# A change to a kernel

A Trainium2 kernel in raw Bass. Each change is traced through the code before it is run; then its result is given, and at the end why.

## The inputs

From the reference program:

~~~python
kernel_name = 'mk_adj_resnorm_d1_adj_512_ba9077'
_drawn_inputs = setup_inputs
def setup_inputs(seed: int = 0):
    np.random.seed(seed)
    _w = jnp.asarray
    def _rec_inputs():
        import jax
        import jax.numpy as jnp
        _gk = jax.random.key(seed)
        x = 7.22e-05 + 1 * jax.random.normal(jax.random.fold_in(_gk, 1), (128, 64, 512), jnp.float32)
        _a = jax.random.bernoulli(jax.random.fold_in(_gk, 2), 0.125, (64, 64))
        _a = jnp.logical_or(_a, jnp.swapaxes(_a, -1, -2))
        _a = jnp.logical_or(_a, jnp.eye(64, dtype=bool))
        adj = _a.astype(jnp.int32)
        return x, adj
    x, adj = _rec_inputs()
    def _L0_gnn_setup():
        import jax, jax.numpy as jnp
        import numpy as np
        LEAKY_ALPHA = 0.01
        NEG_INF = -1000000000.0
        LN_EPS = 1e-05
        def _gat_heads(x, adj, W, a):
            O = W.shape[-1]
            Wh = jnp.einsum('bnf,hfo->bhno', x, W)
            f1 = jnp.einsum('bhno,ho->bhn', Wh, a[:, :O])
            f2 = jnp.einsum('bhno,ho->bhn', Wh, a[:, O:])
            e = f1[:, :, :, None] + f2[:, :, None, :]
            e = jnp.where(e > 0, e, LEAKY_ALPHA * e)
            e = jnp.where(adj[None, None] > 0, e, NEG_INF)
            attn = jax.nn.softmax(e, axis=-1)
            return jnp.einsum('bhnm,bhmo->bhno', attn, Wh)
        key = jax.random.key(seed)
        ks = jax.random.split(key, 10)
        B, N, F_in, F_hid, H, F_out, D_ff = (8, 2048, 512, 512, 4, 512, 512)
        s = 0.05
        return {'enc_inputs': jax.random.normal(ks[0], (B, N, F_in), jnp.float32), 'adj': jax.random.randint(ks[1], (N, N), 0, 2, jnp.int32), 'W_heads': jax.random.normal(ks[2], (H, F_in, F_hid), jnp.float32) * s, 'a_heads': jax.random.normal(ks[3], (H, 2 * F_hid), jnp.float32) * s, 'W_out': jax.random.normal(ks[4], (H * F_hid, F_out), jnp.float32) * s, 'a_out': jax.random.normal(ks[5], (2 * F_out,), jnp.float32) * s, 'w1': jax.random.normal(ks[6], (F_out, D_ff), jnp.float32) * s, 'b1': jnp.zeros((D_ff,), jnp.float32), 'w2': jax.random.normal(ks[7], (D_ff, F_out), jnp.float32) * s, 'b2': jnp.zeros((F_out,), jnp.float32), 'ln_gamma': jnp.ones((F_out,), jnp.float32), 'ln_beta': jnp.zeros((F_out,), jnp.float32)}
    _L0_gnn_all = _L0_gnn_setup()
    _L0_gnn_in = {k: v for k, v in _L0_gnn_all.items() if k in ('W_heads', 'a_heads', 'W_out', 'a_out', 'w1', 'b1', 'w2', 'b2', 'ln_gamma', 'ln_beta', )}
    del _L0_gnn_all
    return {
        "x": x,
        "adj": adj,
        "L0_gnn_W_heads": _L0_gnn_in["W_heads"],
        "L0_gnn_a_heads": _L0_gnn_in["a_heads"],
        "L0_gnn_W_out": _L0_gnn_in["W_out"],
        "L0_gnn_a_out": _L0_gnn_in["a_out"],
        "L0_gnn_w1": _L0_gnn_in["w1"],
        "L0_gnn_b1": _L0_gnn_in["b1"],
        "L0_gnn_w2": _L0_gnn_in["w2"],
        "L0_gnn_b2": _L0_gnn_in["b2"],
        "L0_gnn_ln_gamma": _L0_gnn_in["ln_gamma"],
        "L0_gnn_ln_beta": _L0_gnn_in["ln_beta"],
    }
def setup_inputs(seed=0):
    import zlib
    import numpy as np
    out = dict(_drawn_inputs(seed))
    spreads = {'L0_gnn_b1': (0.0, 0.1),
     'L0_gnn_b2': (0.0, 0.1),
     'L0_gnn_ln_gamma': (1.0, 0.2),
     'L0_gnn_ln_beta': (0.0, 0.1)}
    factors = {}
    for name, (base, spread) in spreads.items():
        noise = np.random.default_rng([zlib.crc32(name.encode()), seed]).standard_normal(out[name].shape)
        drawn = base * np.exp(spread * noise) if base else spread * noise
        out[name] = jnp.asarray(drawn.astype(out[name].dtype))
    for name, factor in factors.items():
        out[name] = (out[name] * factor).astype(out[name].dtype)
    return out
~~~

## The kernel

This version passes the check below. Parts that the changes do not touch are left out, as marked.

~~~python
from contextlib import ExitStack
import numpy as np
def build(nc, x, x_t, adj, w_heads, a_heads, w_out, a_out, w1, b1, w2, b2, gamma, beta, mid, out):
    import concourse.bass as bass
    from concourse import mybir
    F32, F32R = mybir.dt.float32, mybir.dt.float32r
    ALU, ACT = mybir.AluOpType, mybir.ActivationFunctionType
    AX = mybir.AxisListType.X
    P = 128
    N = adj.shape[0]
    NH, F, O = w_heads.shape
    FT = F // P
    OT = O // P
    CB = 4
    CP = CB // 2
    T = CB * N
    CHUNKS = x.shape[0] // T
    TILES = NH * OT
    GQ = FT * CP
    LAG = 3
    RING = LAG + 1
    ALPHA = 0.01
    MASKED, OPEN = -1.0e9, 3.0e38
    DT = w1.shape[1] // P
    EPS = 1e-5
# ... lines 26 to 28 left out
    assert CB == NH and 2 * N == P and T == 256 and F == 512 and O == 512 and CHUNKS % 2 == 0 and CHUNKS > 4
    with ExitStack() as ctx:
        def sb(name, shape, dt=F32):
            return ctx.enter_context(nc.sbuf_tensor(name, shape, dt))
        def sem(name):
            return ctx.enter_context(nc.semaphore(name))
        with nc.sbuf_tensor("wh_raw", [P, NH, FT, O], F32) as wh_raw, \
                nc.sbuf_tensor("wo_raw", [P, TILES, O], F32) as wo_raw:
            pass
        with ExitStack() as feed_forward:
            def sb_ff(name, shape, dt=F32):
                return feed_forward.enter_context(nc.sbuf_tensor(name, shape, dt))
            with nc.sbuf_tensor("w1_raw", [P, FT, DT * P], F32) as w1_raw, \
                    nc.sbuf_tensor("w2_raw", [P, DT, F], F32) as w2_raw:
                pass
            w1_lo, w2_lo = sb_ff("w1_lo", [P, FT, DT * P], F32R), sb_ff("w2_lo", [P, DT, F], F32R)
            hid_hi, hid_lo = sb_ff("hid_hi", [P, DT, T], F32R), sb_ff("hid_lo", [P, DT, T], F32R)
            x_again = sb_ff("x_again", [P, 2, CP, F])
            ob = sb_ff("ob", [P, CP, F])
# ... lines 48 to 60 left out
        x_split = sb("x_split", [P, CB, F], F32R)
        attn_t_hi = sb("attn_t_hi", [P, CP, NH, P], F32R)
        attn_t_lo = sb("attn_t_lo", [P, CP, NH, P], F32R)
        wo_hi = sb("wo_hi", [P, TILES, O], F32R)
        u = sb("u", [P, FT, 2 * NH])
        a_row = sb("a_row", [P, 2, O])
        x_dup = sb("x_dup", [P, F])
        with nc.sbuf_tensor("diag", [P, 2, CP, NH, N], F32R) as diag:
            pass
        attn = sb("attn", [P, CP, NH, 2, N])
        g_hi = sb("g_hi", [P, NH, FT, T], F32R)
        g_lo = sb("g_lo", [P, NH, FT, T], F32R)
        h_full = sb("h_full", [P, 2, T])
        h_hi = sb("h_hi", [P, RING, T], F32R)
        h_lo = sb("h_lo", [P, RING, T], F32R)
        logits = sb("logits", [P, CP, 2 * NH])
        logits2 = sb("logits2", [P, 2, CP])
        attn2 = sb("attn2", [P, CP, N])
        attn2_bd = sb("attn2_bd", [P, CP, P])
        attn2_t_hi = sb("attn2_t_hi", [P, CP, P], F32R)
# ... lines 81 to 99 left out
        with nc.sbuf_tensor("adj_i", [P, N], mybir.dt.int32) as adj_i:
            pass
        limit = sb("limit", [P, N])
        def bank(name):
            return ctx.enter_context(nc.psum_tensor(name, [P, 512], F32))
        t_ps = [[bank(f"t_ps{k}{p}") for p in range(CP)] for k in range(2)]
        h_ps = [bank(f"h_ps{k}") for k in range(2)]
        x_ps = [bank(f"x_ps{k}") for k in range(2)]
        g_banks = h_ps + x_ps
        ot_ps, hid_ps, y_ps = x_ps[0], h_ps, t_ps[CHUNKS % 2]
        adj_in, a_row_in = sem("adj_in"), sem("a_row_in")
        a_heads_in = [sem(f"a_heads_in{h}") for h in range(NH)]
        wh_in = [sem(f"wh_in{h}") for h in range(NH)]
        wo_in = [sem(f"wo_in{k}") for k in range(2)]
        x_in, x_t_in, mid_out = sem("x_in"), sem("x_t_in"), sem("mid_out")
        const_step, const_done, limit_done = sem("const_step"), sem("const_done"), sem("limit_done")
        wh_hi_done, wh_lo_done, u_done = sem("wh_hi_done"), sem("wh_lo_done"), sem("u_done")
        wo_hi_done, wo_lo_done = sem("wo_hi_done"), sem("wo_lo_done")
        x_hi_done, x_lo_done = sem("x_hi_done"), sem("x_lo_done")
        f2_step = sem("f2_step")
        logits_ps, logits_sb = sem("logits_ps"), sem("logits_sb")
        diag_done, spread_ps, scores_done, exps_done = (
            sem("diag_done"), sem("spread_ps"), sem("scores_done"), sem("exps_done"))
        attn_done, attn_t_ps, attn_t_hi_done, attn_t_lo_done = (
            sem("attn_done"), sem("attn_t_ps"), sem("attn_t_hi_done"), sem("attn_t_lo_done"))
        front_step = sem("front_step")
        g_ps, g_hi_done, g_lo_done = sem("g_ps"), sem("g_hi_done"), sem("g_lo_done")
# ... lines 127 to 147 left out
            sem("mean2_done"), sem("std2_done"), sem("res_done"), sem("eps_done"))
        stats_done, inv_done = [sem(f"stats_done{k}") for k in range(2)], [sem(f"inv_done{k}") for k in range(2)]
        scaled, aggr_turn = sem("scaled"), sem("aggr_turn")
        block = ctx.enter_context(nc.Block())
        f2_hi, f2_lo = (s[:, :].rearrange("p (a h) -> p a h", a=CP) for s in (row_max, row_sum))
        attn_flat = attn[:, :, :, :, :].rearrange("p a h d n -> p (a h d n)")
        attn_g = attn[:, :, :, :, :].rearrange("p a h d n -> p (a h) d n")
        scores_g, attn_copy = attn_g[:, :, 0, :], attn_g[:, :, 1, :]
        HALF = TILES // 2
        a_all = wo_raw[:, HALF:HALF + 2 * NH, :]
        HEAD_TILES = NH * FT
        def after(eng, what, count):
            if not isinstance(count, int) or count > 0:
                eng.wait_ge(what, count)
        LAST = CHUNKS - 1
        LAYERS_TILES, LAYERS_PAIRS = CHUNKS * TILES, CHUNKS * CP
        first_of = lambda c: isinstance(c, int) and c == 0
        def chunks(eng, iteration):
            iteration(0, 0, first=True, last=False)
            iteration(1, 1, first=False, last=False)
            with eng.Fori(1, CHUNKS // 2 - 1, 1) as i:
                iteration(i * 2, 0, first=False, last=False)
                iteration(i * 2 + 1, 1, first=False, last=False)
            iteration(CHUNKS - 2, 0, first=False, last=False)
            iteration(CHUNKS - 1, 1, first=False, last=True)
        @block.sync
        def _(sp):
            for half in range(2):
                sp.dma_start(adj_i[half * N:(half + 1) * N, :], adj).then_inc(adj_in, 16)
            def load_wo(k):
                part = slice(k * HALF, (k + 1) * HALF)
                sp.dma_start(wo_raw[:, part, :], w_out.rearrange("(v p) o -> p v o", p=P)[:, part, :])\
                    .then_inc(wo_in[k], 16)
            def load_x(c, b):
                after(sp, x_lo_done, c * CB + b)
                for half in range(2):
                    sp.dma_start(x_dup[half * N:(half + 1) * N, :],
                                 x[bass.ts(c * CB + b, N), :]).then_inc(x_in, 16)
            def load_x_t(c, p):
                if p == 0:
                    after(sp, attn_t_ps, c * CP)
                sp.dma_start(attn_flat[:, p * F:(p + 1) * F], x_t[bass.ts(c * CP + p, P), :])\
                    .then_inc(x_t_in, 16)
            def front(c):
                for p in range(CP):
                    load_x_t(c, p)
                for b in range(CB):
                    load_x(c, b)
            def tail(c):
                for p in range(CP):
                    sp.wait_ge(o_elu, c * CP + p + 1)
                    sp.dma_start(mid[bass.ts(c * CP + p, P), :], o_buf[:, :]).then_inc(mid_out, 16)
            def iteration(c, par, first, last):
                if not last:
                    front(c + 1)
                if last:
                    sp.wait_ge(g_ps, CHUNKS * GQ)
                    load_o(0, 0)
                    load_o(1, 1)
                    sp.wait_ge(h_ps_done, LAST * TILES + 2 * OT)
                    sp.dma_start(w1_raw[:, :, :], w1.rearrange("(a p) d -> p a d", p=P)).then_inc(w_in, 16)
                    sp.dma_start(w2_raw[:, :, :], w2.rearrange("(a p) f -> p a f", p=P)).then_inc(w_in, 16)
                if not first:
                    tail(c - 1)
            def load_o(c, par):
                after(sp, ot_ps_done, (c - 1) * CP)
                after(sp, ob_done, (c - 1) * CP)
                sp.wait_ge(mid_out, (c + 1) * CP * 16)
                sp.dma_start(o_in[:, par, :, :], mid_v[:, bass.ds(c * CP, CP), :]).then_inc(o_load[par], 16)
            def load_x_again(c, par):
                after(sp, xb_done, (c - 1) * CP)
                sp.dma_start(x_again[:, par, :, :], x_v[:, bass.ds(c * CP, CP), :]).then_inc(x_load[par], 16)
            def save(c):
                for p in range(CP):
                    sp.wait_ge(res_done, c * CP + p + 1)
                    sp.dma_start(out[bass.ts(c * CP + p, P), :], res[:, p, :]).then_inc(store[p], 16)
            def ff_iteration(c, par, first, last):
                if not last and not first:
                    load_o(c + 1, 1 - par)
                    load_x_again(c + 1, 1 - par)
                if isinstance(c, int) and c == 1:
                    tail(LAST)
                if not first:
                    save(c - 1)
            def load_head(h):
                sp.dma_start(a_all[:, 2 * h:2 * h + 2, :].rearrange("p k o -> p (k o)"),
                             a_heads[h:h + 1, :].partition_broadcast(P)).then_inc(a_heads_in[h], 16)
                sp.dma_start(wh_raw[:, h, :, :], w_heads[h].rearrange("(a p) o -> p a o", p=P))\
                    .then_inc(wh_in[h], 16)
            load_head(0)
            load_x(0, 0)
            load_head(1)
            load_head(2)
            for p in range(CP):
                load_x_t(0, p)
            load_head(3)
            for b in range(1, CB):
                load_x(0, b)
            load_wo(0)
            sp.dma_start(a_row[:, :, :].rearrange("p a o -> p (a o)"),
                         a_out[0:1, :].partition_broadcast(P)).then_inc(a_row_in, 16)
            sp.dma_start(b1_col[:, :], b1).then_inc(row_in, 16)
            sp.wait_ge(u_done, 2 * HEAD_TILES)
            load_wo(1)
            chunks(sp, iteration)
            sp.wait_ge(h_ps_done, LAYERS_TILES)
            for to, row in ((b2_row, b2), (gamma_row, gamma), (beta_row, beta)):
                sp.dma_start(to[:, :], row.partition_broadcast(P)).then_inc(row_in, 16)
            load_x_again(0, 0)
            load_x_again(1, 1)
            chunks(sp, ff_iteration)
            save(LAST)
            for p in range(CP):
                sp.wait_ge(store[p], 16 * CHUNKS)
        @block.tensor
        def _(pe):
            mm, transpose = nc.tensor.matmul, nc.tensor.transpose
            def logits_of(c):
                pe.wait_ge(x_t_in, (c + 1) * CP * 16)
                after(pe, g_lo_done, c * GQ - 1)
                for p in range(CP):
                    for ft in range(FT):
                        last = mm(x_ps[0][:, p * 2 * NH:(p + 1) * 2 * NH],
                                  attn_flat[:, p * F + ft * P:p * F + (ft + 1) * P], u[:, ft, :],
                                  start=ft == 0, stop=ft == FT - 1)
                last.then_inc(logits_ps, 1)
            def spread(c):
                pe.wait_ge(diag_done, (c + 1) * 2)
                for k in range(2):
                    last = mm(x_ps[0][:, :], same_batch[:, :], diag[:, k, :, :, :].rearrange("p a h n -> p (a h n)"),
                              start=k == 0, stop=k == 1)
                last.then_inc(spread_ps, 1)
            def transpose_attn(c, p):
                if p == 0:
                    pe.wait_ge(attn_done, c + 1)
                else:
                    pe.wait_ge(attn_t_lo_done, c * CP + p)
                for h in range(NH):
                    twice = attn[:, p, h, :, :].rearrange("p d n -> p (d n)")
                    last = transpose(x_ps[0][:, h * P:(h + 1) * P], twice, ident[:, :])
                last.then_inc(attn_t_ps, 1)
            def gather(c, q):
                ft, p = q // CP, q % CP
                if q == 0:
                    pe.wait_ge(attn_t_lo_done, c * CP + CP)
                    pe.wait_ge(x_lo_done, (c + 1) * CB)
                if q < 2:
                    after(pe, h_elu, c * TILES - 1 + q)
                elif q == 3:
                    after(pe, o_elu, (c - 1) * CP)
                elif q > 3:
                    pe.wait_ge(g_lo_done, c * GQ + q - 3)
                for b in range(2):
                    to = g_banks[q % 4][:, b * T:(b + 1) * T]
                    xb = x_split[:, 2 * p + b, ft * P:(ft + 1) * P]
                    mm(to, xb, attn_t_hi[:, p, :, b * N:(b + 1) * N], start=True, stop=False)
                    last = mm(to, xb, attn_t_lo[:, p, :, b * N:(b + 1) * N], start=False, stop=True)
                last.then_inc(g_ps, 1)
            def head(c, v):
                h, ot = v // OT, v % OT
                after(pe, h_elu, c * TILES + v - 1)
                to = h_ps[v % 2][:, 0:T]
                if v == 1:
                    pe.wait_ge(g_lo_done, (c + 1) * GQ)
                for ft in range(FT):
                    if v == 0:
                        pe.wait_ge(g_lo_done, c * GQ + max((ft + 1) * CP, 5))
                    w_hi = wh_hi[:, h, ft, ot * P:(ot + 1) * P]
                    w_lo = wh_lo[:, h, ft, ot * P:(ot + 1) * P]
# ... lines 317 to 333 left out
            def spread2(c, in_loop):
                pe.wait_ge(diag2_done, c + 1)
                if in_loop:
                    pe.wait_ge(g_lo_done, (c + 2) * GQ)
                else:
                    after(pe, o_elu, c * CP)
                mm(x_ps[1][:, 0:P], same_batch[:, :].bitcast(F32), attn2[:, :, :], start=True, stop=True)\
                    .then_inc(spread2_ps, 1)
            def transpose_attn2(c):
                pe.wait_ge(attn2_done, c + 1)
                for p in range(CP):
                    last = transpose(x_ps[1][:, p * P:(p + 1) * P], attn2_bd[:, p, :], ident[:, :])
                last.then_inc(attn2_t_ps, 1)
# ... lines 347 to 356 left out
            def iteration(c, par, first, last):
# ... lines 358 to 364 left out
                for v in range(TILES):
                    if first and v % OT == 0:
                        pe.wait_ge(wh_lo_done, FT * (v // OT + 1))
                    head(c, v)
                    if v >= LAG:
# ... lines 370 to 388 left out
            def transpose_o(c, par, turn, p):
                if p == 0:
                    pe.wait_ge(o_load[par], turn * 16)
                after(pe, ot_lo_done, c * CP + p)
                for ft in range(FT):
                    last = transpose(ot_ps[:, ft * P:(ft + 1) * P], o_in[:, par, p, ft * P:(ft + 1) * P],
                                     ident[:, :])
                last.then_inc(ot_ps_done, 1)
# ... lines 397 to 407 left out
            def result(c, p):
                after(pe, y_done, (c - 1) * CP + p + 1)
                if first_of(c):
                    pe.wait_ge(t_lo_done, LAST * CP)
                for dt in range(DT):
                    if p == 0:
                        pe.wait_ge(hid_lo_done, c * DT + dt + 1)
                    a, b = (s[:, dt, p * P:(p + 1) * P] for s in (hid_hi, hid_lo))
                    to = y_ps[p][:, :]
                    mm(to, a, w2_hi[:, dt, :], start=dt == 0, stop=False)
                    mm(to, a, w2_lo[:, dt, :], start=False, stop=False)
                    end = mm(to, b, w2_hi[:, dt, :], start=False, stop=dt == DT - 1)
                end.then_inc(y_ps_done, 1)
            def ff_iteration(c, par, last, next_turn):
                zeroth, second = first_of(c), isinstance(c, int) and c == 1
                if second:
                    attend2(LAST, 0)
                for dt in range(DT):
                    if zeroth and dt == 3:
                        spread2(LAST, False)
                    if second and dt == 2:
                        attend2(LAST, 1)
                    hidden(c, dt)
                for p in range(CP):
                    if zeroth and p == 1:
                        transpose_attn2(LAST)
                    if not last:
                        transpose_o(c + 1, 1 - par, next_turn, p)
                    result(c, p)
            pe.wait_ge(u_done, 2 * HEAD_TILES)
            pe.wait_ge(const_done, 1)
            logits_of(0)
            spread(0)
            transpose_attn(0, 0)
            transpose_attn(0, 1)
            chunks(pe, iteration)
            for v in range(TILES - LAG, TILES):
                add_out(LAST, LAST % 2, v)
                if v - (TILES - LAG) < CP:
# ... lines 447 to 457 left out
        def _(act):
            copy, exp = ACT.Copy, ACT.Exp
            def g_round(c, q):
                ft, p = q // CP, q % CP
                if q == 0:
                    after(act, h_ps_done, c * TILES)
                act.wait_ge(g_ps, c * GQ + q + 1)
                to = g_hi[:, :, ft, p * P:(p + 1) * P].rearrange("p h (b n) -> p b h n", b=2)
                act.activation(to, g_banks[q % 4][:, :].rearrange("p (b h n) -> p b h n", b=2, h=NH), copy)\
                    .then_inc(g_hi_done, 1)
            def x_round(c, b):
                act.wait_ge(x_in, (c * CB + b + 1) * 32)
                if b == 0:
                    after(act, g_ps, c * GQ)
                act.activation(x_split[:, b, :], x_dup[:, :], copy).then_inc(x_hi_done, 1)
            def exps(c):
                act.wait_ge(scores_done, c + 1)
                act.activation(scores_g, scores_g, exp).then_inc(exps_done, 1)
            def attn_t_round(c, p):
                act.wait_ge(attn_t_ps, c * CP + p + 1)
                after(act, g_ps, c * GQ)
                act.activation(attn_t_hi[:, p, :, :].rearrange("p h n -> p (h n)"), x_ps[0][:, :], copy)\
                    .then_inc(attn_t_hi_done, 1)
            def exps2(c):
                act.wait_ge(scores2_done, c + 1)
                act.activation(attn2[:, :, :], attn2[:, :, :], exp).then_inc(exps2_done, 1)
            def attn2_t_round(c):
                act.wait_ge(attn2_t_ps, c + 1)
                after(act, o_ps, c * CP)
                act.activation(attn2_t_hi[:, :, :].rearrange("p a n -> p (a n)"), x_ps[1][:, 0:CP * P], copy)\
                    .then_inc(attn2_t_hi_done, 1)
            def t_round(c, par, p):
                if p == 0:
                    act.wait_ge(t_done, (c + 1) * TILES)
                after(act, o_ps, c * CP + p)
                act.activation(t_hi[:, :], t_ps[par][p][:, :], copy).then_inc(t_hi_done, 1)
            def out_exp(c, p):
                act.wait_ge(o_ps, c * CP + p + 1)
                act.wait_ge(logits2_done, c + 1)
                after(act, mid_out, (c * CP + p) * 16)
                act.activation(o_buf[:, :], x_ps[1][:, :], exp).then_inc(o_exp, 1)
            def iteration(c, par, first, last):
                for q in range(GQ):
                    g_round(c, q)
                for v in range(TILES):
                    act.wait_ge(h_ps_done, c * TILES + v + 1)
                    after(act, h_lo_done, c * TILES + v - 1)
                    act.activation(h_full[:, v % 2, :], h_ps[v % 2][:, 0:T], exp).then_inc(h_exp, 1)
                    if first:
                        wo_round(v)
# ... lines 508 to 530 left out
                    after(act, t_done, c * TILES + v - LAG)
                    act.activation(h_hi[:, v % RING, :], h_full[:, v % 2, :], copy).then_inc(h_hi_done, 1)
            def weights_round(ft):
                act.wait_ge(w_in, 32)
                act.activation(w1_hi[:, ft, :], w1_raw[:, ft, :], copy).then_inc(w_hi_done, 1)
                act.activation(w2_hi[:, ft, :], w2_raw[:, ft, :], copy).then_inc(w_hi_done, 1)
            def ot_round(c, p):
                act.wait_ge(ot_ps_done, c * CP + p + 1)
                after(act, hid_ps_done, c * DT)
                act.activation(ot_hi[:, :, p * P:(p + 1) * P],
                               ot_ps[:, :].rearrange("p (f n) -> p f n", f=FT), copy).then_inc(ot_hi_done, 1)
            def deviation(c, k, ready, done):
                act.wait_ge(ready, (c + 1) * CP)
                act.activation(std[:, k, :], moments[:, k, :, 1], ACT.Sqrt, bias=eps[:, :]).then_inc(done, 1)
            def ff_iteration(c, par, first, last):
                second = isinstance(c, int) and c == 1
                if second:
                    out_exp(LAST, 0)
                    t_round(LAST, LAST % 2, 1)
                for dt in range(DT):
                    if dt == 2:
                        if second:
                            out_exp(LAST, 1)
                        if not first:
                            deviation(c - 1, 0, mean_done, std_done)
                    act.wait_ge(hid_ps_done, c * DT + dt + 1)
                    after(act, hid_lo_done, c * DT + dt - 1)
                    act.activation(hid[:, dt % 2, :], hid_ps[dt % 2][:, 0:T], ACT.Relu, bias=b1_col[:, dt:dt + 1])\
                        .then_inc(hid_done, 1)
                    act.wait_ge(hid_done, c * DT + dt + 1)
                    if dt == 0:
                        after(act, y_ps_done, c * CP)
                    act.activation(hid_hi[:, dt, :], hid[:, dt % 2, :], copy).then_inc(hid_hi_done, 1)
                if first:
                    exps2(LAST)
                if not last:
                    ot_round(c + 1, 0)
                if first:
                    attn2_t_round(LAST)
                    t_round(LAST, LAST % 2, 0)
                else:
                    deviation(c - 1, 1, mean2_done, std2_done)
                if not last:
                    ot_round(c + 1, 1)
            def wo_round(k):
                act.wait_ge(wo_in[k // HALF], 16)
                act.activation(wo_hi[:, k, :], wo_raw[:, k, :], copy).then_inc(wo_hi_done, 1)
            for h in range(NH):
                act.wait_ge(wh_in[h], 16)
                for ft in range(FT):
                    act.activation(wh_hi[:, h, ft, :], wh_raw[:, h, ft, :], copy).then_inc(wh_hi_done, 1)
                x_round(0, h)
            exps(0)
            attn_t_round(0, 0)
            attn_t_round(0, 1)
            chunks(act, iteration)
            for p in range(CP):
                ot_round(0, p)
            act.wait_ge(row_in, 64)
            act.wait_ge(eps_done, 1)
            chunks(act, ff_iteration)
            deviation(LAST, 0, mean_done, std_done)
            deviation(LAST, 1, mean2_done, std2_done)
        @block.vector
        def _(dve):
            tt, ts, stt = nc.vector.tensor_tensor, nc.vector.tensor_scalar, nc.vector.scalar_tensor_tensor
            def logits_out(c):
                dve.wait_ge(logits_ps, c + 1)
                after(dve, diag_done, c * 2)
                nc.vector.tensor_copy(logits[:, :, :].rearrange("p a k -> p (a k)"),
                                      x_ps[0][:, 0:CP * 2 * NH]).then_inc(f2_step, 1)
                f2 = logits[:, :, NH:2 * NH]
                dve.wait_ge(f2_step, c * 2 + 1)
                nc.vector.tensor_copy(f2_hi.bitcast(F32R), f2).then_inc(f2_step, 1)
                dve.wait_ge(f2_step, c * 2 + 2)
                tt(f2_lo, f2, f2_hi, ALU.subtract).then_inc(logits_sb, 1)
            def scores(c):
                dve.wait_ge(spread_ps, c + 1)
                dve.wait_ge(logits_sb, c + 1)
                spread_view = x_ps[0][:, :].rearrange("p (a h n) -> p a h n", a=CP, h=NH)
                f1 = logits[:, :, 0:NH].unsqueeze(3).to_broadcast([P, CP, NH, N])
                sc, base = scores_g, c * 6
                tt(attn[:, :, :, 0, :], spread_view, f1, ALU.add).then_inc(front_step, 1)
                dve.wait_ge(front_step, base + 1)
                stt(sc, sc, ALPHA, sc, ALU.mult, ALU.max).then_inc(front_step, 1)
                dve.wait_ge(front_step, base + 2)
                tt(sc, sc, limit[:, :].unsqueeze(1).to_broadcast([P, CP * NH, N]), ALU.min)\
                    .then_inc(front_step, 1)
                dve.wait_ge(front_step, base + 3)
                nc.vector.tensor_reduce(row_max[:, :], sc, AX, ALU.max).then_inc(front_step, 1)
                dve.wait_ge(front_step, base + 4)
                tt(sc, sc, row_max[:, :].unsqueeze(2).to_broadcast([P, CP * NH, N]), ALU.subtract)\
                    .then_inc(scores_done, 1)
            def normalise(c):
                base = c * 6 + 4
                dve.wait_ge(exps_done, c + 1)
                nc.vector.tensor_reduce(row_sum[:, :], scores_g, AX, ALU.add).then_inc(front_step, 1)
                dve.wait_ge(front_step, base + 1)
                nc.vector.reciprocal(row_inv[:, :], row_sum[:, :]).then_inc(front_step, 1)
                dve.wait_ge(front_step, base + 2)
                inv = row_inv[:, :].unsqueeze(2).to_broadcast([P, CP * NH, N])
                tt(attn_copy, scores_g, inv, ALU.mult)
                tt(scores_g, scores_g, inv, ALU.mult).then_inc(attn_done, 1)
            def attn_t_rest(c, p):
                dve.wait_ge(attn_t_hi_done, c * CP + p + 1)
                hi, lo = (s[:, p, :, :].rearrange("p h n -> p (h n)") for s in (attn_t_hi, attn_t_lo))
                tt(lo, x_ps[0][:, :], hi.bitcast(F32), ALU.subtract).then_inc(attn_t_lo_done, 1)
            def g_rest(c, q):
                ft, p = q // CP, q % CP
                dve.wait_ge(g_hi_done, c * GQ + q + 1)
                hi, lo = (s[:, :, ft, p * P:(p + 1) * P].rearrange("p h (b n) -> p b h n", b=2)
                          for s in (g_hi, g_lo))
                tt(lo, g_banks[q % 4][:, :].rearrange("p (b h n) -> p b h n", b=2, h=NH), hi.bitcast(F32),
                   ALU.subtract).then_inc(g_lo_done, 1)
            def logits2_of(c, par, p):
                if p == 0:
# ... lines 647 to 687 left out
            def attn2_t_rest(c):
                dve.wait_ge(attn2_t_hi_done, c + 1)
                hi, lo = (s[:, :, :].rearrange("p a n -> p (a n)") for s in (attn2_t_hi, attn2_t_lo))
                tt(lo, x_ps[1][:, 0:CP * P], hi.bitcast(F32), ALU.subtract).then_inc(attn2_t_lo_done, 1)
            def t_rest(c, par, p):
                dve.wait_ge(t_hi_done, c * CP + p + 1)
                tt(t_lo[:, :], t_ps[par][p][:, :], t_hi[:, :].bitcast(F32), ALU.subtract)\
                    .then_inc(t_lo_done, 1)
            def out_elu(c, p):
                dve.wait_ge(o_exp, c * CP + p + 1)
                ts(o_buf[:, :], o_buf[:, :], 1.0, -1.0, ALU.min, ALU.add).then_inc(o_min, 1)
                dve.wait_ge(o_min, c * CP + p + 1)
                tt(o_buf[:, :], x_ps[1][:, :], o_buf[:, :], ALU.max).then_inc(o_elu, 1)
# ... lines 701 to 741 left out
            def weights_rest(ft):
                for k, (raw, hi, lo) in enumerate(((w1_raw, w1_hi, w1_lo), (w2_raw, w2_hi, w2_lo))):
                    dve.wait_ge(w_hi_done, 2 * ft + k + 1)
                    tt(lo[:, ft, :], raw[:, ft, :], hi[:, ft, :].bitcast(F32), ALU.subtract).then_inc(w_lo_done, 1)
            def ot_rest(c, p):
                dve.wait_ge(ot_hi_done, c * CP + p + 1)
                hi, lo = (s[:, :, p * P:(p + 1) * P] for s in (ot_hi, ot_lo))
                tt(lo, ot_ps[:, :].rearrange("p (f n) -> p f n", f=FT), hi.bitcast(F32), ALU.subtract)\
                    .then_inc(ot_lo_done, 1)
            def moments_of(c, k, source, step, ready):
                for p in range(CP):
                    dve.wait_ge(step, c * CP + p + 1)
                    nc.vector.bn_stats(stats[:, k, p, :], source[:, p, :]).then_inc(stats_done[k], 1)
                dve.wait_ge(stats_done[k], (c + 1) * CP)
                dve.sem_inc(aggr_turn, 1)
                for p in range(CP):
                    nc.vector.bn_aggr(moments[:, k, p, :], stats[:, k, p, :]).then_inc(ready, 1)
            def inverse(c, k, done):
                dve.wait_ge(done, c + 1)
                nc.vector.reciprocal(inv_std[:, k, :], std[:, k, :]).then_inc(inv_done[k], 1)
                dve.wait_ge(inv_done[k], c + 1)
            def norms(c, rest1, rest2):
                for p in range(CP):
                    dve.wait_ge(y_ps_done, c * CP + p + 1)
                    dve.wait_ge(ob_done, c * CP + p + 1)
                    tt(y[:, p, :], y_ps[p][:, :], ob[:, p, :], ALU.add).then_inc(y_done, 1)
                    if p == 0 and rest1:
                        ot_rest(c + 1, 1)
# ... lines 770 to 773 left out
                for p in range(CP):
                    dve.wait_ge(mean_done, c * CP + p + 1)
                    stt(z[:, p, :], y[:, p, :], moments[:, 0, p, 0:1], gamma_row[:, :], ALU.subtract,
                        ALU.mult).then_inc(scaled, 1)
                if first_of(c):
                    out_elu(LAST, 1)
# ... lines 780 to 789 left out
                for p in range(CP):
                    after(dve, store[p], c * 16)
                    dve.wait_ge(mean2_done, c * CP + p + 1)
                    ts(res[:, p, :], z[:, p, :], moments[:, 1, p, 0:1], inv_std[:, 1, p:p + 1],
                       ALU.subtract, ALU.mult).then_inc(res_done, 1)
            def ff_iteration(c, par, first, last):
                if first:
                    scores2(LAST)
                    normalise2(LAST)
                    ot_rest(1, 0)
                    attn2_t_rest(LAST)
                    t_rest(LAST, LAST % 2, 0)
                else:
                    norms(c - 1, True, not last)
            dve.wait_ge(adj_in, 32)
            ts(limit[:, :], adj_i[:, :], 0.0, OPEN, ALU.is_gt, ALU.mult).then_inc(limit_done, 1)
            dve.wait_ge(limit_done, 1)
            ts(limit[:, :], limit[:, :], MASKED, None, ALU.add).then_inc(limit_done, 1)
            dve.wait_ge(limit_done, 2)
            dve.wait_ge(const_done, 1)
            nc.vector.memset(attn2_bd[:, :, :], 0.0)
            for i in range(HEAD_TILES):
                h, ft = i // FT, i % FT
                dve.wait_ge(wh_in[h], 16)
                dve.wait_ge(a_heads_in[h], 16)
                for j in range(2):
                    after(dve, u_done, 2 * i + j - 1)
                    nc.vector.tensor_tensor_reduce(
                        out=h_ps[j][:, :], in0=wh_raw[:, h, ft, :], in1=a_all[:, 2 * h + j, :], scale=1.0, scalar=0.0,
                        op0=ALU.mult, op1=ALU.add, accum_out=u[:, ft, j * NH + h:j * NH + h + 1])\
                        .then_inc(u_done, 1)
            logits_out(0)
            scores(0)
            normalise(0)
            attn_t_rest(0, 0)
            attn_t_rest(0, 1)
            nc.vector.memset(eps[:, :], EPS).then_inc(eps_done, 1)
            chunks(dve, iteration)
            for p in range(CP):
                ot_rest(0, p)
# ... lines 830 to 835 left out
        def _(pool):
            tt = nc.gpsimd.tensor_tensor
            def x_rest(c, b):
                n = c * CB + b
                pool.wait_ge(x_hi_done, n + 1)
                rest = x_split[N:P, b, :]
                tt(rest, x_dup[N:P, :], rest.bitcast(F32), ALU.subtract).then_inc(x_lo_done, 1)
                pool.wait_ge(x_lo_done, n + 1)
            def diagonal(c):
                pool.wait_ge(logits_sb, c + 1)
                pool.wait_ge(logits_ps, c + 1)
                for k, part in enumerate((f2_hi, f2_lo)):
                    tt(diag[:, k, :, :, :], part.unsqueeze(3).to_broadcast([P, CP, NH, N]),
                       node_ident[:, :].unsqueeze(1).unsqueeze(1).to_broadcast([P, CP, NH, N]), ALU.mult)\
                        .then_inc(diag_done, 1)
            def diagonal2(c):
                pool.wait_ge(logits2_done, c + 1)
                after(pool, attn2_done, c)
                tt(attn2[:, :, :], logits2[:, 1, :].unsqueeze(2).to_broadcast([P, CP, N]),
                   node_ident[:, :].unsqueeze(1).to_broadcast([P, CP, N]), ALU.mult).then_inc(diag2_done, 1)
            def iteration(c, par, first, last):
                for v in range(TILES):
                    pool.wait_ge(h_hi_done, c * TILES + v + 1)
                    tt(h_lo[:, v % RING, :], h_full[:, v % 2, :], h_hi[:, v % RING, :].bitcast(F32),
                       ALU.subtract).then_inc(h_lo_done, 1)
                    if v == 1 and not first:
                        diagonal2(c - 1)
                    if not last:
                        if v in (2, 5, 8, 11):
                            pool.wait_ge(h_lo_done, c * TILES + v + 1)
                            x_rest(c + 1, v // 3)
                        if v == 3:
                            diagonal(c + 1)
            def sums(c, par, turn):
                for p in range(CP):
                    n = c * CP + p
                    pool.wait_ge(o_load[par], turn * 16)
                    after(pool, y_done, n - CP + 1)
                    tt(ob[:, p, :], o_in[:, par, p, :], b2_row[:, :], ALU.add).then_inc(ob_done, 1)
                    pool.wait_ge(x_load[par], turn * 16)
                    after(pool, z_done, n - CP + 1)
                    tt(xb[:, p, :], x_again[:, par, p, :], beta_row[:, :], ALU.add).then_inc(xb_done, 1)
            def ff_iteration(c, par, turn):
                for dt in range(DT):
                    pool.wait_ge(hid_hi_done, c * DT + dt + 1)
                    after(pool, y_ps_done, c * CP)
                    tt(hid_lo[:, dt, :], hid[:, dt % 2, :], hid_hi[:, dt, :].bitcast(F32), ALU.subtract)\
                        .then_inc(hid_lo_done, 1)
                    if first_of(c) and dt == 0:
                        diagonal2(LAST)
                sums(c, par, turn)
            in_batch = attn2_bd[:, 0, :]
            nc.gpsimd.memset(in_batch, 0.0).then_inc(const_step, 1)
            nc.gpsimd.memset(ident[:, :], 0.0).then_inc(const_step, 1)
            pool.wait_ge(const_step, 2)
            nc.gpsimd.memset(in_batch[0:N, 0:N], 1.0).then_inc(const_step, 1)
            pool.wait_ge(const_step, 3)
            nc.gpsimd.memset(in_batch[N:P, N:P], 1.0).then_inc(const_step, 1)
            pool.wait_ge(const_step, 4)
            tt(same_batch[:, :], in_batch, in_batch, ALU.mult).then_inc(const_step, 1)
            nc.gpsimd.affine_select(out=ident[:, :], in_=ident[:, :], compare_op=ALU.not_equal, fill=1.0,
                                    base=0, pattern=[[-1, P]], channel_multiplier=1)\
                .then_inc(const_step, 1)
            pool.wait_ge(const_step, 6)
            tt(node_ident[:, :], ident[:, 0:N], ident[:, N:P], ALU.add).then_inc(const_done, 1)
            pool.wait_ge(const_done, 1)
            for i in range(HEAD_TILES):
                h, ft = i // FT, i % FT
                pool.wait_ge(wh_hi_done, i + 1)
                pool.wait_ge(u_done, 2 * (i + 1))
                tt(wh_lo[:, h, ft, :], wh_raw[:, h, ft, :], wh_hi[:, h, ft, :].bitcast(F32), ALU.subtract)\
                    .then_inc(wh_lo_done, 1)
                if i == HEAD_TILES - FT - 1:
                    diagonal(0)
                    pool.wait_ge(diag_done, 2)
                if ft == FT - 1:
                    pool.wait_ge(wh_lo_done, i + 1)
                    x_rest(0, h)
            chunks(pool, iteration)
            pool.wait_ge(t_done, LAYERS_TILES)
            pool.wait_ge(row_in, 64)
            ff_iteration(0, 0, 1)
            ff_iteration(1, 1, 1)
            with pool.Fori(1, CHUNKS // 2 - 1, 1) as i:
                ff_iteration(i * 2, 0, i + 1)
                ff_iteration(i * 2 + 1, 1, i + 1)
            ff_iteration(CHUNKS - 2, 0, CHUNKS // 2)
            ff_iteration(LAST, 1, CHUNKS // 2)
_INS = ["x", "x_t", "adj", "w_heads", "a_heads", "w_out", "a_out", "w1", "b1", "w2", "b2", "gamma", "beta"]
def kernel(**inputs):
    import concourse.bacc as bacc
    from concourse import mybir
    from concourse.bass_utils import run_bass_kernel_spmd as run
    a = {k.removeprefix("L0_gnn_"): np.asarray(v) for k, v in inputs.items()}
    batches, nodes, features = a["x"].shape
    x = a["x"].reshape(batches * nodes, features)
    x_t = x.reshape(-1, 128, features // 128, 128).transpose(0, 3, 2, 1).reshape(-1, features)
    arrays = {
        "x": x, "x_t": x_t, "adj": a["adj"], "w_heads": a["W_heads"], "a_heads": a["a_heads"],
        "w_out": a["W_out"], "a_out": a["a_out"].reshape(1, -1), "w1": a["w1"],
        "b1": a["b1"].reshape(-1, 128).T, "w2": a["w2"], "b2": a["b2"].reshape(1, -1),
        "gamma": a["ln_gamma"].reshape(1, -1), "beta": a["ln_beta"].reshape(1, -1),
    }
    arrays = {f"in_{k}": np.ascontiguousarray(v) for k, v in arrays.items()}
    nc = bacc.Bacc("TRN2", target_bir_lowering=False, num_devices=1)
    args = [nc.dram_tensor(f"in_{k}", arrays[f"in_{k}"].shape, mybir.dt.from_np(arrays[f"in_{k}"].dtype),
                           kind="ExternalInput").ap() for k in _INS]
    mid = nc.dram_tensor("mid", x.shape, mybir.dt.float32, kind="Internal").ap()
    out = nc.dram_tensor("out", x.shape, mybir.dt.float32, kind="ExternalOutput").ap()
    build(nc, *args, mid, out)
    r = run(nc, [arrays], core_ids=[0])
    return r.results[0]["out"].reshape(batches, nodes, features)
~~~

## The check

Each version is built for the chip and then run in the instruction-level simulator with its race detector on. The run must end, and the outputs must be finite and agree with the reference within bounds. A version can fail by a data race, a semaphore race, a deadlock, NaN or inf, wrong values, a read of memory that it has not written, or a refusal by the build. The simulator fills memory that was never written with NaN and refuses most reads of bytes that still belong to an earlier tile. The race detector takes semaphore waits and drains, with what follows from them, as order. Queue order serves between TensorE's matmuls and transposes, except in the row-tile case below; on another engine it does not order a compute instruction's write after an earlier compute instruction's read, whatever the distance. It also counts as data races, when nothing orders them, two engines on one PSUM bank and 32-partition quadrant, reads included; two matmuls from different row tiles of one tiling mode into one bank and quadrant; and two Pool instructions in which different Q7 cores both read or both write the same 16 partitions, the cores being counted from each operand's start partition. A wait on an engine's compute instruction covers its earlier compute instructions. Most reads of SBUF or PSUM bytes last written under another tensor's name are refused, padding included.

## Change 1, to the kernel above

~~~diff
--- before.py
+++ after.py
@@ -1,6 +1,6 @@
 from contextlib import ExitStack
 import numpy as np
-def build(nc, x, x_t, adj, w_heads, a_heads, w_out, a_out, w1, b1, w2, b2, gamma, beta, mid, out):
+def build(nc, x, x_t, adj, w_heads, w_heads_t, a_heads, w_out, a_out, w1, b1, w2, b2, gamma, beta, mid, out):
     import concourse.bass as bass
     from concourse import mybir
     F32, F32R = mybir.dt.float32, mybir.dt.float32r
@@ -35,6 +35,9 @@
         with nc.sbuf_tensor("wh_raw", [P, NH, FT, O], F32) as wh_raw, \
                 nc.sbuf_tensor("wo_raw", [P, TILES, O], F32) as wo_raw:
             pass
+        with nc.sbuf_tensor("below_wt", [P, NH, FT, O], F32), \
+                nc.sbuf_tensor("wt_raw", [P, NH, OT, F], F32) as wt_raw:
+            pass
         with ExitStack() as feed_forward:
             def sb_ff(name, shape, dt=F32):
                 return feed_forward.enter_context(nc.sbuf_tensor(name, shape, dt))
@@ -68,6 +71,9 @@
         with nc.sbuf_tensor("diag", [P, 2, CP, NH, N], F32R) as diag:
             pass
         attn = sb("attn", [P, CP, NH, 2, N])
+        a_cols = sb("a_cols", [P, NH, OT, 2])
+        with nc.sbuf_tensor("x_first", [P, CB, F], F32) as x_first:
+            pass
         g_hi = sb("g_hi", [P, NH, FT, T], F32R)
         g_lo = sb("g_lo", [P, NH, FT, T], F32R)
         h_full = sb("h_full", [P, 2, T])
@@ -106,14 +112,16 @@
         h_ps = [bank(f"h_ps{k}") for k in range(2)]
         x_ps = [bank(f"x_ps{k}") for k in range(2)]
         g_banks = h_ps + x_ps
+        u_ps = t_ps[0][0]
         ot_ps, hid_ps, y_ps = x_ps[0], h_ps, t_ps[CHUNKS % 2]
         adj_in, a_row_in = sem("adj_in"), sem("a_row_in")
-        a_heads_in = [sem(f"a_heads_in{h}") for h in range(NH)]
+        a_cols_in, x_first_in = sem("a_cols_in"), sem("x_first_in")
+        wt_in = [sem(f"wt_in{h}") for h in range(NH)]
         wh_in = [sem(f"wh_in{h}") for h in range(NH)]
         wo_in = [sem(f"wo_in{k}") for k in range(2)]
         x_in, x_t_in, mid_out = sem("x_in"), sem("x_t_in"), sem("mid_out")
         const_step, const_done, limit_done = sem("const_step"), sem("const_done"), sem("limit_done")
-        wh_hi_done, wh_lo_done, u_done = sem("wh_hi_done"), sem("wh_lo_done"), sem("u_done")
+        wh_hi_done, wh_lo_done, u_ps_done, u_done = sem("wh_hi_done"), sem("wh_lo_done"), sem("u_ps_done"), sem("u_done")
         wo_hi_done, wo_lo_done = sem("wo_hi_done"), sem("wo_lo_done")
         x_hi_done, x_lo_done = sem("x_hi_done"), sem("x_lo_done")
         f2_step = sem("f2_step")
@@ -154,7 +162,6 @@
         attn_g = attn[:, :, :, :, :].rearrange("p a h d n -> p (a h) d n")
         scores_g, attn_copy = attn_g[:, :, 0, :], attn_g[:, :, 1, :]
         HALF = TILES // 2
-        a_all = wo_raw[:, HALF:HALF + 2 * NH, :]
         HEAD_TILES = NH * FT
         def after(eng, what, count):
             if not isinstance(count, int) or count > 0:
@@ -179,7 +186,7 @@
                 sp.dma_start(wo_raw[:, part, :], w_out.rearrange("(v p) o -> p v o", p=P)[:, part, :])\
                     .then_inc(wo_in[k], 16)
             def load_x(c, b):
-                after(sp, x_lo_done, c * CB + b)
+                sp.wait_ge(x_lo_done, c * CB + b)
                 for half in range(2):
                     sp.dma_start(x_dup[half * N:(half + 1) * N, :],
                                  x[bass.ts(c * CB + b, N), :]).then_inc(x_in, 16)
@@ -229,26 +236,30 @@
                     tail(LAST)
                 if not first:
                     save(c - 1)
+            def load_head_t(h):
+                sp.dma_start(wt_raw[:, h, :, :], w_heads_t[h].rearrange("(a p) f -> p a f", p=P))\
+                    .then_inc(wt_in[h], 16)
             def load_head(h):
-                sp.dma_start(a_all[:, 2 * h:2 * h + 2, :].rearrange("p k o -> p (k o)"),
-                             a_heads[h:h + 1, :].partition_broadcast(P)).then_inc(a_heads_in[h], 16)
                 sp.dma_start(wh_raw[:, h, :, :], w_heads[h].rearrange("(a p) o -> p a o", p=P))\
                     .then_inc(wh_in[h], 16)
-            load_head(0)
-            load_x(0, 0)
-            load_head(1)
-            load_head(2)
+            sp.dma_start(a_cols[:, :, :, :].rearrange("p h a j -> p (h a j)"), a_heads).then_inc(a_cols_in, 16)
+            load_head_t(0)
+            load_head_t(1)
+            for half in range(2):
+                sp.dma_start(x_first[half * N:(half + 1) * N, :, :],
+                             x[0:CB * N, :].rearrange("(b n) f -> n b f", n=N)).then_inc(x_first_in, 16)
             for p in range(CP):
                 load_x_t(0, p)
-            load_head(3)
-            for b in range(1, CB):
-                load_x(0, b)
-            load_wo(0)
+            for h in range(2, NH):
+                load_head_t(h)
+            for h in range(NH):
+                load_head(h)
+            sp.wait_ge(u_ps_done, NH)
+            for k in range(2):
+                load_wo(k)
             sp.dma_start(a_row[:, :, :].rearrange("p a o -> p (a o)"),
                          a_out[0:1, :].partition_broadcast(P)).then_inc(a_row_in, 16)
             sp.dma_start(b1_col[:, :], b1).then_inc(row_in, 16)
-            sp.wait_ge(u_done, 2 * HEAD_TILES)
-            load_wo(1)
             chunks(sp, iteration)
             sp.wait_ge(h_ps_done, LAYERS_TILES)
             for to, row in ((b2_row, b2), (gamma_row, gamma), (beta_row, beta)):
@@ -434,7 +445,18 @@
                     if not last:
                         transpose_o(c + 1, 1 - par, next_turn, p)
                     result(c, p)
-            pe.wait_ge(u_done, 2 * HEAD_TILES)
+            def fold(h):
+                pe.wait_ge(wt_in[h], 16)
+                for ft in range(FT):
+                    to = u_ps[:, (h * FT + ft) * 2:(h * FT + ft) * 2 + 2]
+                    for ot in range(OT):
+                        last = mm(to, wt_raw[:, h, ot, ft * P:(ft + 1) * P], a_cols[:, h, ot, :],
+                                  start=ot == 0, stop=ot == OT - 1)
+                last.then_inc(u_ps_done, 1)
+            pe.wait_ge(a_cols_in, 16)
+            for h in range(NH):
+                fold(h)
+            pe.wait_ge(u_done, 1)
             pe.wait_ge(const_done, 1)
             logits_of(0)
             spread(0)
@@ -466,9 +488,9 @@
                 act.activation(to, g_banks[q % 4][:, :].rearrange("p (b h n) -> p b h n", b=2, h=NH), copy)\
                     .then_inc(g_hi_done, 1)
             def x_round(c, b):
-                act.wait_ge(x_in, (c * CB + b + 1) * 32)
+                act.wait_ge(x_in, (c * CB + b + 1 - CB) * 32)
                 if b == 0:
-                    after(act, g_ps, c * GQ)
+                    act.wait_ge(g_ps, c * GQ)
                 act.activation(x_split[:, b, :], x_dup[:, :], copy).then_inc(x_hi_done, 1)
             def exps(c):
                 act.wait_ge(scores_done, c + 1)
@@ -575,12 +597,15 @@
             def wo_round(k):
                 act.wait_ge(wo_in[k // HALF], 16)
                 act.activation(wo_hi[:, k, :], wo_raw[:, k, :], copy).then_inc(wo_hi_done, 1)
+            act.wait_ge(x_first_in, 32)
+            for b in range(CB):
+                act.activation(x_split[:, b, :], x_first[:, b, :], copy).then_inc(x_hi_done, 1)
             for h in range(NH):
+                if h == 2:
+                    exps(0)
                 act.wait_ge(wh_in[h], 16)
                 for ft in range(FT):
                     act.activation(wh_hi[:, h, ft, :], wh_raw[:, h, ft, :], copy).then_inc(wh_hi_done, 1)
-                x_round(0, h)
-            exps(0)
             attn_t_round(0, 0)
             attn_t_round(0, 1)
             chunks(act, iteration)
@@ -808,16 +833,10 @@
             dve.wait_ge(limit_done, 2)
             dve.wait_ge(const_done, 1)
             nc.vector.memset(attn2_bd[:, :, :], 0.0)
-            for i in range(HEAD_TILES):
-                h, ft = i // FT, i % FT
-                dve.wait_ge(wh_in[h], 16)
-                dve.wait_ge(a_heads_in[h], 16)
-                for j in range(2):
-                    after(dve, u_done, 2 * i + j - 1)
-                    nc.vector.tensor_tensor_reduce(
-                        out=h_ps[j][:, :], in0=wh_raw[:, h, ft, :], in1=a_all[:, 2 * h + j, :], scale=1.0, scalar=0.0,
-                        op0=ALU.mult, op1=ALU.add, accum_out=u[:, ft, j * NH + h:j * NH + h + 1])\
-                        .then_inc(u_done, 1)
+            dve.wait_ge(u_ps_done, NH)
+            nc.vector.tensor_copy(u[:, :, :].rearrange("p f (j h) -> p f j h", j=2),
+                                  u_ps[:, 0:HEAD_TILES * 2].rearrange("p (h f j) -> p f j h", h=NH, f=FT))\
+                .then_inc(u_done, 1)
             logits_out(0)
             scores(0)
             normalise(0)
@@ -899,18 +918,18 @@
             pool.wait_ge(const_step, 6)
             tt(node_ident[:, :], ident[:, 0:N], ident[:, N:P], ALU.add).then_inc(const_done, 1)
             pool.wait_ge(const_done, 1)
+            for b in range(CB):
+                pool.wait_ge(x_hi_done, b + 1)
+                rest = x_split[N:P, b, :]
+                tt(rest, x_first[N:P, b, :], rest.bitcast(F32), ALU.subtract).then_inc(x_lo_done, 1)
+            pool.wait_ge(x_lo_done, CB)
             for i in range(HEAD_TILES):
                 h, ft = i // FT, i % FT
+                if i == FT:
+                    diagonal(0)
                 pool.wait_ge(wh_hi_done, i + 1)
-                pool.wait_ge(u_done, 2 * (i + 1))
                 tt(wh_lo[:, h, ft, :], wh_raw[:, h, ft, :], wh_hi[:, h, ft, :].bitcast(F32), ALU.subtract)\
                     .then_inc(wh_lo_done, 1)
-                if i == HEAD_TILES - FT - 1:
-                    diagonal(0)
-                    pool.wait_ge(diag_done, 2)
-                if ft == FT - 1:
-                    pool.wait_ge(wh_lo_done, i + 1)
-                    x_rest(0, h)
             chunks(pool, iteration)
             pool.wait_ge(t_done, LAYERS_TILES)
             pool.wait_ge(row_in, 64)
@@ -921,7 +940,7 @@
                 ff_iteration(i * 2 + 1, 1, i + 1)
             ff_iteration(CHUNKS - 2, 0, CHUNKS // 2)
             ff_iteration(LAST, 1, CHUNKS // 2)
-_INS = ["x", "x_t", "adj", "w_heads", "a_heads", "w_out", "a_out", "w1", "b1", "w2", "b2", "gamma", "beta"]
+_INS = ["x", "x_t", "adj", "w_heads", "w_heads_t", "a_heads", "w_out", "a_out", "w1", "b1", "w2", "b2", "gamma", "beta"]
 def kernel(**inputs):
     import concourse.bacc as bacc
     from concourse import mybir
@@ -931,7 +950,9 @@
     x = a["x"].reshape(batches * nodes, features)
     x_t = x.reshape(-1, 128, features // 128, 128).transpose(0, 3, 2, 1).reshape(-1, features)
     arrays = {
-        "x": x, "x_t": x_t, "adj": a["adj"], "w_heads": a["W_heads"], "a_heads": a["a_heads"],
+        "x": x, "x_t": x_t, "adj": a["adj"], "w_heads": a["W_heads"],
+        "w_heads_t": a["W_heads"].transpose(0, 2, 1),
+        "a_heads": a["a_heads"].reshape(a["a_heads"].shape[0], 2, -1, 128).transpose(3, 0, 2, 1).reshape(128, -1),
         "w_out": a["W_out"], "a_out": a["a_out"].reshape(1, -1), "w1": a["w1"],
         "b1": a["b1"].reshape(-1, 128).T, "w2": a["w2"], "b2": a["b2"].reshape(1, -1),
         "gamma": a["ln_gamma"].reshape(1, -1), "beta": a["ln_beta"].reshape(1, -1),
~~~

### Trace

1. The diff, in order.
- `build` and `_INS` gain `w_heads_t`.
- `wt_raw` is placed above `below_wt`, on freed bytes.
- `a_cols` (128 bytes) is added, and `x_first` (8 KiB) is placed on freed bytes before `g_hi`.
- `u_ps = t_ps[0][0]`. `a_heads_in` goes; `a_cols_in`, `x_first_in`, `wt_in`, `u_ps_done` come. `a_all` goes.
- SP: `load_x` always waits, `load_head_t` is new, the start order changes, and both `load_wo` follow `u_ps_done`.
- PE: `fold` is new, and `u_done` is awaited at 1.
- ACT: `x_in` targets drop by CB, the first chunk comes from `x_first`, and `exps(0)` moves to h == 2.
- DVE: the reductions become one copy.
- Pool: first-chunk remainders come before the weights, `diagonal(0)` moves to i == 4, and several waits go.
- Host: transposed weights and rearranged `a_heads`.

2. Does the host layout match `fold`? `a_heads` (4, 1024) becomes (h, j, ot, p), then (p, h, ot, j), flattened to 32 columns, which is `a_cols` as "p h a j". `w_heads_t[h]` has rows o and columns f, so `wt_raw[p, h, ot, f]` = W[h, f, ot*128+p]. The matmul takes K = o, M = 128 features, N = 2, giving the sum over o of W[f,o]·a[j,o]. For h=0, ft=0 it fills columns 0:2; for h=3, ft=3 columns 30:32. The copy reads "(h f j)" into "f j h", and `u` holds column j*4+h. For h=2, ft=1, j=1: source column (8+1)*2+1 = 19, destination `u[:, 1, 6]`. These agree with the old `accum_out` column.

3. PSUM bits in `u_ps`: sixteen groups of four matmuls run one after another, and none stays open when the next starts. Per the Trainium skill's PSUM page, `first_mm` clears bits and not data, so columns of finished groups survive. All operands are fp32 in SBUF and the output is fp32. The DVE copy has one PSUM input and three free dimensions.

4. Who else touches that bank? DVE reads after `u_ps_done` 4, carried by the last matmul of head 3. PE then waits `u_done` 1 before `logits_of(0)`, so every later write to `t_ps[0][0]` follows the read. `add_out` is left out, but it is queued behind that wait. The removed `h_ps` scratch writes leave no consumer: `gather(0, 0)` starts that bank with `start=True`.

5. Bytes of `wt_raw`: `below_wt` is 4*4*512*4 = 32768 bytes, as is `wh_raw`, so `wt_raw` covers `wo_raw` exactly. Could `load_wo` overwrite it while PE reads? SP has `sp.wait_ge(u_ps_done, NH)` first, and that count covers all folds. Head loads go to `wh_raw`, outside it. Each head has its own `wt_in` semaphore, reaching 16 before its fold. `a_cols_in` 16 covers `a_cols`.

6. `x_first` lies on the first 8 KiB of the 16 KiB `g_hi`. Two DMAs fill partitions 0:64 and 64:128 with [64, 4, 512], source row b*64+n, totalling 32. ACT waits 32. Could `g_round(0, 0)` write `g_hi` while the rows are still being read? It waits `g_ps` 1, `gather(0, 0)` waits `x_lo_done` 4, and Pool waited `x_hi_done` 4 before its fourth subtraction. Both readers have finished by then. Each `g_hi` block is written under its own name before `head` uses it, through `g_lo_done`.

7. `x_in` counts. First `load_x` is (1, 0): it waits `x_lo_done` 4, supplied by the four start subtractions, and adds 32. `x_round(1, 0)` needs (4+0+1-4)*32 = 32; (1, 3) needs 128; a middle one (10, 2) needs (40+3-4)*32 = 1248, after 39 loads; the last, (c, 3), needs c*4*32, matching c*4 loads. The next load always waits the previous `x_lo_done`, so no later DMA can fill an earlier count. `x_split` is rewritten only after `g_ps` c*8, as before.

8. Pool core rule. Operands starting at partition 64 use other cores than full-height ones. Is each switch waited? `node_ident` precedes `pool.wait_ge(const_done, 1)`; then four upper-half subtractions run with the same mapping; then `pool.wait_ge(x_lo_done, CB)` precedes the full-height `wh_lo`. The removed `diag_done` and `wh_lo_done` waits guarded a following `x_rest`, which is gone here. In the loop, `x_rest(1, 0)` follows `h_lo_done` 3, which covers the earlier Pool work. It ends with its own wait before the full-height work at v = 3. That suspicion closes on every switch.

9. Are the removed `u_done` waits still needed? Pool's `wh_lo` may reuse `wh_raw` bytes; DVE no longer reads `wh_raw`, and ACT's read is covered by `wh_hi_done` i+1. The DMA finish follows through ACT's `wh_in[h]`.

10. Deadlock walk. SP issues x_t, all `wt` and all head loads without a wait. Pool makes `const_done` before any wait on weights. PE folds on `wt_in`, DVE copies, PE passes `u_done` and `const_done` and gives `logits_ps` 1. DVE gives `logits_sb` 1. Pool passes x, then `wh_hi_done` 4 from ACT's head 0, and runs `diagonal(0)`; `diag_done` is 2. PE spreads and DVE scores. ACT, after head 1, takes `exps(0)`; its heads 0 and 1 wait only on DMA. Pool's i = 8 waits ACT's ninth rounding, after `exps`, and nothing `exps` needs lies behind it. DVE normalises, PE transposes, and ACT rounds attention after head 3. SP passes `u_ps_done` 4 independently. No cycle appears.

11. Does `diag`, whose 4096 bytes match `attn`, meet x_t or the scores? Pool waits `logits_ps` 1, after PE's x_t reads; DVE writes `attn` after `spread_ps` 1. The `x_ps[0]` read in `logits_out` precedes `spread` through `logits_sb` and `diag_done`. Ordering is complete.

12. Space. Both raw overlays peak at the old 64 KiB, and `x_first` fits under `g_hi`. Permanent growth is 128 bytes. Declarations are left out, so the total cannot be formed; the large tensors seen are many, leaving some doubt. Semaphores rise by three.

13. Forecast: nothing examined fails. The riskiest new access is `x_first` under `g_hi`, closed by `pe.wait_ge(x_lo_done, (c + 1) * CB)`; next is `wt_raw` under `wo_raw`, closed by `sp.wait_ge(u_ps_done, NH)`. Residual doubt lies in unseen declarations and unseen waits on altered counters. A pass is expected.

Verdict before the run: it passes the check (chance of passing: 86 in 100).

### Result

The version passed the check. It also gave the right result on a Trainium2 chip.

## Why change 1 passed

A near version failed with a data race:

~~~text
RaceCondition: Serialization hazard (Pool instruction with Q7 core 0 reading SBUF partitions 64-79 then Pool instruction with Q7 core 4 reading SBUF partitions 64-79): the earlier instruction is Pool instruction #16 and engine Pool is only synchronized with Pool instructions through #12 when the current instruction issues; two Q7 cores both reading, or both writing, the same 16 SBUF partitions at the same time can corrupt data and hang the Pool engine (seen on trn2 hardware). Make the Pool engine wait for the earlier instruction's completion before it issues the current one.
Earlier instruction:
[cut]
~~~

From that version to this one:

~~~diff
--- before.py
+++ after.py
@@ -923,4 +923,5 @@
                 rest = x_split[N:P, b, :]
                 tt(rest, x_first[N:P, b, :], rest.bitcast(F32), ALU.subtract).then_inc(x_lo_done, 1)
+            pool.wait_ge(x_lo_done, CB)
             for i in range(HEAD_TILES):
                 h, ft = i // FT, i % FT
~~~

The risk sits on Pool where operands change start partition. Each start subtraction works on `x_split[N:P, b, :]` and `x_first[N:P, b, :]`, so partitions 64-79 belong to core 0. The first `wh_lo` subtraction starts at partition 0, so core 4 serves those partitions.

`pool.wait_ge(x_lo_done, CB)` stands between them. The four subtractions each add 1 to `x_lo_done`, so 4 means that the last has completed. At i = 0 the following `pool.wait_ge(wh_hi_done, i + 1)` counts ACT's work and covers no Pool instruction.

The near version lacks only that line. Its message names a core 0 read of partitions 64-79, then a core 4 read of the same partitions, with Pool synchronized only through #12 when #16 is the earlier instruction. The likely pair is the b = 3 subtraction and `wh_lo` at i = 0. The deciding rule comes from the message: two Q7 cores both reading, or both writing, the same 16 partitions need a completion wait, or an explicit drain, between them. The Trainium skill's GPSIMD page agrees that consecutive Pool instructions are not a barrier between cores.

In the kernel before the change, the wait at the end of `x_rest` guarded this passage. Other switches keep waits too: `const_done` before the subtractions, `h_lo_done` before each `x_rest`, and its closing wait afterwards.

The trace in hindsight. The forecast was right. Step 8 decided it: it found the switch from upper-half to full-height operands and named `pool.wait_ge(x_lo_done, CB)`, the line whose absence fails the near version. Recounted: source column 19, the `x_in` target 1248 after 39 loads, 8192 bytes of `x_first` under 16384 of `g_hi`, and three more semaphores net.

Step 9's reuse of `wh_raw` bytes by `wh_lo` rests on left-out declarations. Step 4 touches the left-out `add_out` but relies on queue order behind `u_done`. The pass settles step 12's open space question and the doubt over unseen waits, for the checker; the chip run gave the right result as well.

To carry over. When Pool work on a partition slice starting at 64 is moved next to full-height Pool work, check that a wait or an explicit drain between them covers the earlier Pool instruction; a wait on ACT's rounding does not give it where, as at i = 0 here, ACT has not itself waited for that Pool work.
